# A change to a kernel

A Trainium2 kernel in raw Bass. Each change is traced through the code before it is run; then its result is given, and at the end why.

## The kernel

This version passes the check below. Parts that the changes do not touch are left out, as marked.

~~~python
from contextlib import ExitStack
import numpy as np
import concourse.bass as bass
from concourse import mybir
ALU = mybir.AluOpType
ACT = mybir.ActivationFunctionType
F32 = mybir.dt.float32
BF16 = mybir.dt.bfloat16
F32R = mybir.dt.float32r
U32 = mybir.dt.uint32
AX_X = mybir.AxisListType.X
P = 128
T = 2048
NT = T // P
CH = 512
NC_ = T // CH
TPC = CH // P
EPS = 1e-5
HEADS = 16
HD = P // HEADS
E0, H0, TOP0 = 8, 256, 2
DI, DS, DCONV, DTR = 256, 16, 4, 8
# ... lines 23 to 31 left out
        self.sem, self.n = sem, 0
# ... lines 33 to 40 left out
class Core:
# ... lines 42 to 47 left out
    def sem(self, name):
        self.stage_sems.append(self.nc.alloc_semaphore(name=name))
        return self.stage_sems[-1]
    def sb(self, name, shape, dt=F32):
        return self.ctx.enter_context(self.nc.sbuf_tensor(name, shape, dt))
    def keep_busy(self, bank, count):
        for _ in range(count):
            self.nc.tensor.matmul(self.ps[:, bank, 0:P], self.ident[:], self.ident[:], start=True, stop=True)
# ... lines 56 to 61 left out
class SplitRows:
    def __init__(self, core, ctx, tag, units, width, weights=None):
        nc = core.nc
        self.core = core
# ... lines 66 to 75 left out
    def round_weight(self, u, weight):
        self.core.nc.scalar.copy(self.w_high[:, u, :], weight).then_inc(self.w_rounded, 1)
    def cut_weight(self, dve, u, weight):
        dve.wait_ge(self.w_rounded, u + 1)
        self.core.nc.vector.tensor_tensor(self.w_low[:, u, :], weight, self.w_high[:, u, :].bitcast(F32),
# ... lines 81 to 86 left out
    def matmul(self, bank, u, cols, chunk):
        nc = self.core.nc
        nc.tensor.matmul(bank, self.w_high[:, u, cols], self.x_high[:, chunk], start=True, stop=False)
        nc.tensor.matmul(bank, self.w_low[:, u, cols], self.x_high[:, chunk], start=False, stop=False)
        return nc.tensor.matmul(bank, self.w_high[:, u, cols], self.x_low[:, chunk], start=False, stop=True)
class FourWeights:
    PIECES = 1 + E1 // 4
    def __init__(self, core):
        self.core = core
# ... lines 96 to 105 left out
    def round_off(self, act, i):
        if i == 0:
            self.core.loaded(act, "sh_up", "w_up1")
        weight, high, _ = self.part(i)
        self.core.nc.scalar.copy(high, weight).then_inc(self.rounded, 1)
    def take_rest(self, dve, i):
        weight, high, low = self.part(i)
        dve.wait_ge(self.rounded, i + 1)
        self.core.nc.vector.tensor_tensor(low, weight, high.bitcast(F32), ALU.subtract).then_inc(self.split, 1)
class ChunkNorm:
    def __init__(self, core, name, banks, early=0, early_bank=None, gain=None, shift=None):
        self.core, self.src, self.out, self.outT = core, core.x, core.xn, core.xnT
# ... lines 118 to 120 left out
        def sb(n, shape):
            return core.sb(f"{name}_{n}", shape)
# ... lines 123 to 129 left out
        sem, name = self.core.sem, self.name
# ... lines 131 to 164 left out
    def turn(self, pe, c):
        nc, core = self.core.nc, self.core
        if c and c < self.early:
            pe.wait_ge(self.T_ready, c)
        for k in range(TPC):
            pe.wait_ge(self.normed, c * TPC + k + 1)
            last = nc.tensor.transpose(self.bank(c)[:, k * P:(k + 1) * P], self.out[:, c * TPC + k, :], core.ident[:])
        last.then_inc(self.turned, 1)
    def copy_turned(self, act, c):
# ... lines 174 to 176 left out
        if self.high is not None:
            nc.scalar.copy(self.high[:, cols], self.bank(c))
        if self.gain is None:
            nc.scalar.copy(self.outT[:, cols], self.bank(c)).then_inc(self.T_ready, 1)
# ... lines 181 to 220 left out
def softmax_attention(core, ln, following):
# ... lines 222 to 235 left out
    UNITS = HEADS * NT
    TAIL = UNITS - LAG_S
    TAIL_BANKS, EARLY_OUT_BANK, LAST_TILES = (6, 4, 5, 0, 1, 2), 3, 3
    OUT_UNITS = range(UNITS - 2 * NC_ + 1, UNITS)
    VROWS = 2 * HD
    with ExitStack() as ctx:
        def sb(name, shape, dt=F32):
            return ctx.enter_context(nc.sbuf_tensor(name, shape, dt))
# ... lines 244 to 480 left out
        def _(pe):
# ... lines 482 to 540 left out
            def tail_score(n):
# ... lines 542 to 547 left out
                if n in (3, 5):
                    pe.wait_ge(max_done, 2 * UNITS - 1 + n // 5)
# ... lines 550 to 556 left out
            def project_out(n):
                g, first = n // 2, n % 2 * (TPC // 2)
                if n == 0:
# ... lines 560 to 562 left out
                    pe.wait_ge(max_done, 2 * UNITS)
# ... lines 564 to 623 left out
            for m in range(TAIL, UNITS):
# ... lines 625 to 630 left out
            weigh_values(UNITS - 2)
            weigh_values(UNITS - 1)
# ... lines 633 to 644 left out
        def _(act):
            def first_k(c):
                cols = slice(c * CH, (c + 1) * CH)
                act.wait_ge(k_found, c + 1)
                nc.scalar.copy(parts[:, 1, 0, cols], core.ps[:, K_BANK[c], :]).then_inc(k_first, 1)
            def second_k(c):
                cols = slice(c * CH, (c + 1) * CH)
                act.wait_ge(k_rest, c + 1)
                nc.scalar.copy(parts[:, 1, 1, cols], whole[1][:, cols]).then_inc(k_second, 1)
            def first_q(c):
                cols = slice(c * CH, (c + 1) * CH)
                act.wait_ge(q_found, c + 1)
                if c:
                    nc.scalar.mul(whole[0][:, cols], core.ps[:, Q_BANK[c], :], SCALE).then_inc(q_whole, 1)
                    act.wait_ge(q_whole, c)
                    nc.scalar.copy(parts[:, 0, 0, cols], whole[0][:, cols]).then_inc(q_first, 1)
                else:
                    nc.scalar.mul(parts[:, 0, 0, cols], core.ps[:, Q_BANK[c], :], SCALE).then_inc(q_first, 1)
            def second_q(c):
                cols = slice(c * CH, (c + 1) * CH)
                act.wait_ge(q_rest, c + 1)
                nc.scalar.copy(parts[:, 0, 1, cols], whole[0][:, cols]).then_inc(q_second, 1)
# ... lines 667 to 686 left out
            for g in range(NC_):
                act.wait_ge(v_found, g + 1)
                nc.scalar.copy(v_all[:, g * TPC:(g + 1) * TPC, :],
# ... lines 690 to 698 left out
            def evacuate(head):
# ... lines 700 to 702 left out
                nc.scalar.copy(o_sb[:], core.ps[:, O_BANK, :]).then_inc(evacuated, 1)
# ... lines 704 to 713 left out
            for m in range(TAIL, UNITS):
# ... lines 715 to 840 left out
def experts_top2(core, tag, ln, following, scan):
    side = core.four_weights
    nc, w = core.nc, core.w
    NH = H0 // P
    LAST = NC_ * E0
    UP, DOWN, SCORES, SCRATCH = 0, 4, 6, 7
    with ExitStack() as ctx:
        def sb(name, shape, dt=F32):
            return ctx.enter_context(nc.sbuf_tensor(f"{tag}_{name}", shape, dt))
# ... lines 850 to 861 left out
        hidden = [sb(f"hidden{i}", [P, NH, CH]) for i in range(2)]
# ... lines 863 to 869 left out
        down_done = core.sem(f"{tag}_down")
# ... lines 871 to 887 left out
        def _(pe):
# ... lines 889 to 896 left out
            def up(n):
                c, e = n // E0, n % E0
                cols = slice(c * CH, (c + 1) * CH)
                if e == 0:
                    pe.wait_ge(ln.x_cut, c + 1)
                if c == 0:
                    pe.wait_ge(cut.w_cut, e + 1)
                for half in range(NH):
                    if n:
                        pe.wait_ge(hidden_done, NH * (n - 1) + half + 1)
                    for k in range(2):
                        col = (k * NH + half) * P
                        cut.matmul(core.ps[:, UP + 2 * half + k, :], e, slice(col, col + P), cols).then_inc(up_done, 1)
            def down(n):
# ... lines 911 to 914 left out
                for k in range(TPC):
                    for half in range(NH):
                        last = nc.tensor.matmul(core.ps[:, DOWN + n % 2, k * P:(k + 1) * P],
                                                hidden[n % 2][:, half, k * P:(k + 1) * P], w["w3"][:, e, half, :],
                                                start=half == 0, stop=half == NH - 1)
                last.then_inc(down_done, 1)
# ... lines 921 to 923 left out
            up(0)
            for n in range(1, LAST):
                c, e = n // E0, n % E0
                up(n)
# ... lines 928 to 945 left out
            down(LAST - 1)
            core.keep_busy(UP, 10)
        @block.scalar
        def _(act):
# ... lines 950 to 964 left out
            for n in range(LAST):
# ... lines 966 to 988 left out
        def _(dve):
            line = core.dve_line
            def multiply(n):
                for half in range(NH):
# ... lines 993 to 995 left out
                    if n >= 2 and half == 0:
                        dve.wait_ge(down_done, n - 1)
                    nc.vector.tensor_tensor(hidden[n % 2][:, half, :], gate[half][:], core.ps[:, UP + 2 * half + 1, :],
                                            ALU.mult).then_inc(hidden_done, 1)
            def add(n):
                c, e = n // E0, n % E0
                dve.wait_ge(down_done, n + 1)
                for k in range(TPC):
# ... lines 1004 to 1007 left out
                    nc.vector.scalar_tensor_tensor(out=xs, in0=core.ps[:, DOWN + n % 2, k * P:(k + 1) * P],
# ... lines 1009 to 1046 left out
            for n in range(LAST):
# ... lines 1048 to 1080 left out
            add(LAST - 1)
            dve.wait_ge(added, LAST * TPC)
# ... lines 1083 to 1089 left out
def selective_scan(core, early_ctx, ln, following):
# ... lines 1091 to 1142 left out
    UNITS = DS * ND
# ... lines 1144 to 1166 left out
    def copy_merged(act):
        act.wait_ge(merged, 1)
        nc.scalar.copy(w_delta[:].rearrange("p d n -> p (d n)"), core.ps[:, FIRST_BANK, :]).then_inc(merged_copied, 1)
# ... lines 1170 to 1206 left out
    def copy_bc(act, c):
        act.wait_ge(xp_done, c + 1)
        bank = core.ps[0:96, XP_BANK if c else FIRST_BANK, :]
        nc.scalar.copy(bc[c % 2][:], bank).then_inc(full_copied, 1)
        nc.scalar.copy(full[c % 2][:], bank).then_inc(full_copied, 1)
    def open_sync(sp):
        store_b(sp, 0)
    def rest(ctx):
        def sb(name, shape, dt=F32):
            return ctx.enter_context(nc.sbuf_tensor(f"s_{name}", shape, dt))
# ... lines 1217 to 1305 left out
        def _(pe):
# ... lines 1307 to 1333 left out
            def add_up(c, s, d):
# ... lines 1335 to 1337 left out
                nc.tensor.matmul(core.ps[:, Y_BANK + d, :], core.ident[:], hc[d][:],
# ... lines 1339 to 1394 left out
        def _(act):
# ... lines 1396 to 1425 left out
            def set_skip(d):
                nc.scalar.activation(skip[:, d, :], core.ident[:], ACT.Identity,
                                     scale=w["Dp"][:, d:d + 1]).then_inc(skip_set, 1)
            def save(c, s):
                g = c * DS + s
                act.wait_ge(scanned, (g + 1) * ND)
                nc.scalar.copy(state[:, s, :], h[g % 2][:, :, CH - 1]).then_inc(saved, 1)
# ... lines 1433 to 1575 left out
def linear_attention(core, ln, following, next_stage):
# ... lines 1577 to 1580 left out
    with ExitStack() as ctx:
        def sb(name, shape, dt=F32):
            return ctx.enter_context(nc.sbuf_tensor(f"l_{name}", shape, dt))
# ... lines 1584 to 1637 left out
        def _(pe):
# ... lines 1639 to 1649 left out
            def turn_k(c):
                pe.wait_ge(k_exp, c + 1)
                for k in range(TPC):
                    last = nc.tensor.transpose(core.ps[:, K_BANK[c], k * P:(k + 1) * P], tile_of(keT, c * TPC + k),
                                               core.ident[:])
                last.then_inc(k_turned, 1)
            def turn_q(g):
                pe.wait_ge(q_exp, TPC * (g + 1))
                for k in range(TPC):
                    last = nc.tensor.transpose(core.ps[:, QT_BANK[g], k * P:(k + 1) * P], q_tok[:, g * TPC + k, :],
                                               core.ident[:])
# ... lines 1661 to 1670 left out
            nc.tensor.transpose(core.ps[:, G_BANK, 0:P], w["Wv1"][:], core.ident[:]).then_inc(wv_turned, 1)
# ... lines 1672 to 1701 left out
        def _(act):
# ... lines 1703 to 1714 left out
            def copy_k(c):
                act.wait_ge(k_turned, c + 1)
                nc.scalar.copy(k_tok[:, c * TPC:(c + 1) * TPC, :],
                               core.ps[:, K_BANK[c], :].rearrange("p (k d) -> p k d", d=P)).then_inc(k_copied, 1)
            def copy_q(g):
                act.wait_ge(q_turned, g + 1)
                nc.scalar.copy(qT[:, g * CH:(g + 1) * CH], core.ps[:, QT_BANK[g], :]).then_inc(q_copied, 1)
            core.act_line.after(act, nc.scalar.activation(warm[:], core.one[:], ACT.Exp))
            act.wait_ge(wv_turned, 1)
            nc.scalar.copy(wvT[:], core.ps[:, G_BANK, 0:P]).then_inc(wv_copied, 1)
            ln.copy_turned(act, NC_ - 1)
            act.wait_ge(vo_done, 1)
            nc.scalar.copy(w_vo[:], core.ps[:, MIX_BANK, 0:P]).then_inc(vo_copied, 1)
# ... lines 1728 to 1766 left out
                                                   op0=ALU.mult, op1=ALU.add).then_inc(added, 1)
            ln.stat_rows(dve, NC_ - 1)
            rate_k(0)
            ln.norm_rows(dve, NC_ - 1)
            rate_k(1)
            rate_q(0)
            rate_k(2)
            rate_q(1)
            rate_k(3)
            dve.wait_ge(k_rated, NC_)
            nc.vector.tensor_reduce(k_max[:], k_maxima[:], AX_X, ALU.max, negate=True).then_inc(kmax_done, 1)
            rate_q(2)
            rate_q(3)
            sum_q(0)
            sum_q(1)
            dve.wait_ge(k_exp, NC_)
            line.after(dve, nc.vector.tensor_reduce(k_sum[:], k_sums[:], AX_X, ALU.add))
            line.after(dve, nc.vector.reciprocal(k_sum[:], k_sum[:]))
            sum_q(2)
            sum_q(3)
            dve.wait_ge(g_done, 1)
            nc.vector.tensor_copy(gathered[:], core.ps[:, G_BANK, 0:P]).then_inc(g_copied, 1)
            dve.wait_ge(mix_done, 1)
            nc.vector.tensor_scalar(mixed[:], core.ps[:, MIX_BANK, 0:P], k_sum[:], SCALE, ALU.mult,
                                    ALU.mult).then_inc(mixed_ready, 1)
            dve.wait_ge(bias_added, NT)
            add(0)
            dve.wait_ge(added, TPC)
            following.stat_rows(dve, 0)
            add(1)
            following.norm_rows(dve, 0)
            add(2)
            add(3)
            dve.wait_ge(added, NT)
            next_stage.open_vector(dve)
class FourChosen:
    def __init__(self, open_sync, open_gpsimd, open_tensor, open_scalar, open_vector, rest):
        self.open_sync, self.open_gpsimd, self.open_tensor = open_sync, open_gpsimd, open_tensor
        self.open_scalar, self.open_vector, self.rest = open_scalar, open_vector, rest
def experts_top4(core, ctx, tag, ln, following, weights):
    nc, w = core.nc, core.w
    PAIRS = E1 // 2
    UNITS = PAIRS + 1
    PG = E1 // GROUPS
    SETS, P_RING = 3, 6
    DOWN, SCRATCH = 2 * SETS, 2 * SETS + 1
    LAST = NC_ * UNITS
    def sb(name, shape, dt=F32):
        return ctx.enter_context(nc.sbuf_tensor(f"{tag}_{name}", shape, dt))
    cut = SplitRows(core, ctx, tag, UNITS, 2 * P, weights)
    xnT = core.xnT
    ln.high, ln.low = cut.x_high, cut.x_low
    EARLY = following.early if following else 0
    scores = sb("scores", [P, NT, E1])
    choice = sb("choice", [P, NT, E1])
    tmp_scores = sb("tmp_scores", [P, NT, E1])
    top8 = sb("top8", [P, NT, 8])
    keep = sb("keep", [P, TPC, E1])
    gt, eq, nth, sel = (sb(n, [P, TPC, E1]) for n in ("gt", "eq", "nth", "sel"))
    above, room, total = (sb(n, [P, TPC]) for n in ("above", "room", "total"))
    hi, lo = (sb(n, [P, TPC * GROUPS, 2]) for n in ("hi", "lo"))
    g_best, g_next, g_low, g_rank = (sb(n, [P, TPC * GROUPS]) for n in ("g_best", "g_next", "g_low", "g_rank"))
    g_beats, g_ties = (sb(n, [P, TPC, GROUPS, GROUPS]) for n in ("g_beats", "g_ties"))
    probs = sb("probs", [P, NT, E1])
    probsT = sb("probsT", [E1, CH])
    spread = [sb(f"spread{i}", [P, CH]) for i in range(P_RING)]
    gate = [sb(f"gate{i}", [P, CH]) for i in range(SETS)]
    hidden = [sb(f"hidden{i}", [P, CH]) for i in range(SETS)]
    warm = sb("warm", [P, 1])
    pd = nc.dram_tensor(f"{tag}_probs_dram", (NC_, E1, CH), F32).ap()
    scored = core.sem(f"{tag}_scored")
    tanh_done = core.sem(f"{tag}_tanh")
    probs_ready = core.sem(f"{tag}_probs_ready")
    probs_turned = core.sem(f"{tag}_probs_turned")
    probs_copied = core.sem(f"{tag}_probs_copied")
    probs_stored = core.sem(f"{tag}_probs_stored")
    spread_loaded = [core.sem(f"{tag}_spread_loaded{i}") for i in range(P_RING)]
    up_done = core.sem(f"{tag}_up")
    gate_done = core.sem(f"{tag}_gate")
    scaled = core.sem(f"{tag}_scaled")
# ... lines 1847 to 1852 stand in the diff
        sp.wait_ge(added, c + 1)
        sp.dma_start(core.out[0, c * CH:(c + 1) * CH].rearrange("(t p) d -> p t d", p=P),
                     core.x[:, c * TPC:(c + 1) * TPC, :]).then_inc(core.out_stored, 16)
    def score(pe, c):
        pe.wait_ge(ln.T_ready, c + 1)
        if c:
            pe.wait_ge(ln.x_cut, c + 1)
        bank = SCRATCH if c else DOWN
        for k in range(TPC):
            last = nc.tensor.matmul(core.ps[:, bank, k * E1:(k + 1) * E1], tile_of(xnT, c * TPC + k),
                                    w["gate1"][:], start=True, stop=True)
        last.then_inc(scored, 1)
    def turn_probs(pe, c):
        pe.wait_ge(probs_ready, c + 1)
        if c == 0:
            pe.wait_ge(ln.x_cut, 1)
        for k in range(TPC):
            last = nc.tensor.transpose(core.ps[0:E1, SCRATCH, k * P:(k + 1) * P], probs[:, c * TPC + k, :],
                                       core.ident[:])
        last.then_inc(probs_turned, 1)
    def up(pe, g):
        c, u = g // UNITS, g % UNITS
        cols = slice(c * CH, (c + 1) * CH)
        if g >= SETS:
            pe.wait_ge(hidden_done, g - SETS + 1)
        if u == 0:
            pe.wait_ge(ln.x_cut, c + 1)
        for k in range(2):
            cut.matmul(core.ps[:, 2 * (g % SETS) + k, :], u, slice(k * P, (k + 1) * P), cols).then_inc(up_done, 1)
    def down(pe, g):
        c, u = g // UNITS, g % UNITS
        pe.wait_ge(hidden_done, g + 1)
        if u == 0 and c == 0:
# ... lines 1886 to 1898 stand in the diff
        nc.scalar.activation(scores[:, c * TPC:(c + 1) * TPC, :],
                             core.ps[:, bank, 0:TPC * E1].rearrange("p (t e) -> p t e", e=E1),
                             ACT.Tanh, scale=0.5).then_inc(tanh_done, 1)
    def silu(act, g):
        u = g % UNITS
        act.wait_ge(up_done, 2 * g + 1)
        if g >= SETS:
            act.wait_ge(hidden_done, g - SETS + 1)
        nc.scalar.activation(gate[g % SETS][0:rows_of(u), :], core.ps[0:rows_of(u), 2 * (g % SETS), :],
                             ACT.Silu).then_inc(gate_done, 1)
    def copy_probs(act, c):
        act.wait_ge(probs_turned, c + 1)
        if c:
            act.wait_ge(probs_stored, 16 * c)
        nc.scalar.copy(probsT[:], core.ps[0:E1, SCRATCH, :]).then_inc(probs_copied, 1)
    line = core.dve_line
    def multiply(dve, g):
        c, u = g // UNITS, g % UNITS
        rows = slice(0, rows_of(u))
        dve.wait_ge(gate_done, g + 1)
        if u:
            m = c * PAIRS + u - 1
            dve.wait_ge(spread_loaded[m % P_RING], 32 * (m // P_RING + 1))
            nc.vector.tensor_tensor(gate[g % SETS][:], gate[g % SETS][:], spread[m % P_RING][:],
                                    ALU.mult).then_inc(scaled, 1)
            dve.wait_ge(scaled, m + 1)
        dve.wait_ge(up_done, 2 * g + 2)
        if g >= SETS:
            dve.wait_ge(down_done, g - SETS + 1)
# ... lines 1928 to 1934 stand in the diff
    def rate_groups(dve, c):
        part = slice(c * TPC, (c + 1) * TPC)
        if c == 0:
            core.loaded(dve, "e_bias", "earlier")
        dve.wait_ge(tanh_done, c + 1)
        line.after(dve, nc.vector.tensor_scalar(scores[:, part, :], scores[:, part, :], 0.5, 0.5, ALU.mult, ALU.add))
        line.after(dve, nc.vector.tensor_tensor(choice[:, part, :], scores[:, part, :],
                                                w["e_bias"][:].unsqueeze(1).to_broadcast([P, TPC, E1]), ALU.add))
        quads = choice[:, part, :].rearrange("p t (g i k) -> p (t g) i k", g=GROUPS, k=2)
        line.mark(nc.vector.tensor_tensor(hi[:], quads[:, :, :, 0], quads[:, :, :, 1], ALU.max))
        line.after(dve, nc.vector.tensor_tensor(lo[:], quads[:, :, :, 0], quads[:, :, :, 1], ALU.min))
        line.mark(nc.vector.tensor_tensor(g_best[:], hi[:, :, 0], hi[:, :, 1], ALU.max))
        line.mark(nc.vector.tensor_tensor(g_next[:], hi[:, :, 0], hi[:, :, 1], ALU.min))
        line.after(dve, nc.vector.tensor_tensor(g_low[:], lo[:, :, 0], lo[:, :, 1], ALU.max))
        line.after(dve, nc.vector.tensor_tensor(g_next[:], g_next[:], g_low[:], ALU.max))
        line.after(dve, nc.vector.tensor_tensor(g_best[:], g_best[:], g_next[:], ALU.add))
    def rank_groups(dve, c):
        best = g_best[:].rearrange("p (t g) -> p t g", g=GROUPS)
        other = best.unsqueeze(2).to_broadcast([P, TPC, GROUPS, GROUPS])
        mine = best.unsqueeze(3).to_broadcast([P, TPC, GROUPS, GROUPS])
        line.mark(nc.vector.tensor_tensor(g_beats[:], other, mine, ALU.is_gt))
        line.after(dve, nc.vector.tensor_tensor(g_ties[:], other, mine, ALU.is_equal))
        earlier = w["earlier"][:].unsqueeze(1).to_broadcast([P, TPC, GROUPS * GROUPS])
        ties = g_ties[:].rearrange("p t g h -> p t (g h)")
        line.after(dve, nc.vector.tensor_tensor(ties, ties, earlier, ALU.mult))
        line.after(dve, nc.vector.tensor_tensor(g_beats[:], g_beats[:], g_ties[:], ALU.add))
        line.after(dve, nc.vector.tensor_reduce(g_rank[:], g_beats[:].rearrange("p t g h -> p (t g) h"), AX_X,
                                                ALU.add))
        line.after(dve, nc.vector.tensor_scalar(g_rank[:], g_rank[:], float(TOPG), None, ALU.is_lt))
    def find_best(dve, c):
        part = slice(c * TPC, (c + 1) * TPC)
        line.after(dve, nc.vector.tensor_tensor(
            tmp_scores[:, part, :].rearrange("p t (g k) -> p (t g) k", g=GROUPS),
            choice[:, part, :].rearrange("p t (g k) -> p (t g) k", g=GROUPS),
            g_rank[:].unsqueeze(2).to_broadcast([P, TPC * GROUPS, PG]), ALU.mult))
        for t in range(c * TPC, (c + 1) * TPC):
            line.mark(nc.vector.max(top8[:, t, :], tmp_scores[:, t, :]))
        line.wait(dve)
        kth = top8[:, part, TOP1 - 1:TOP1].to_broadcast([P, TPC, E1])
        line.mark(nc.vector.tensor_tensor(gt[:], tmp_scores[:, part, :], kth, ALU.is_gt))
        line.after(dve, nc.vector.tensor_tensor(eq[:], tmp_scores[:, part, :], kth, ALU.is_equal))
    def select(dve, c):
        line.mark(nc.vector.tensor_tensor_scan(out=nth[:].rearrange("p t e -> p (t e)"),
                                               data0=keep[:].rearrange("p t e -> p (t e)"),
                                               data1=eq[:].rearrange("p t e -> p (t e)"),
                                               initial=0.0, op0=ALU.mult, op1=ALU.add))
        line.after(dve, nc.vector.tensor_reduce(above[:], gt[:], AX_X, ALU.add))
        line.after(dve, nc.vector.tensor_scalar(room[:], above[:], -1.0, float(TOP1), ALU.mult, ALU.add))
        line.after(dve, nc.vector.tensor_tensor(nth[:], nth[:], room[:].unsqueeze(2).to_broadcast([P, TPC, E1]),
                                                ALU.is_le))
        line.after(dve, nc.vector.tensor_tensor(nth[:], nth[:], eq[:], ALU.mult))
        line.after(dve, nc.vector.tensor_tensor(sel[:], gt[:], nth[:], ALU.add))
    def weigh(dve, c):
        part = slice(c * TPC, (c + 1) * TPC)
        line.after(dve, nc.vector.tensor_tensor(gt[:], scores[:, part, :], sel[:], ALU.mult))
        line.after(dve, nc.vector.tensor_reduce(total[:], gt[:], AX_X, ALU.add))
        line.after(dve, nc.vector.tensor_scalar(total[:], total[:], 1e-20, 1.0 / SCALING, ALU.add, ALU.mult))
        line.after(dve, nc.vector.reciprocal(total[:], total[:]))
        nc.vector.tensor_tensor(probs[:, part, :], gt[:], total[:].unsqueeze(2).to_broadcast([P, TPC, E1]),
                                ALU.mult).then_inc(probs_ready, 1)
    def place_spread(sp, m):
        c, pair = m // PAIRS, m % PAIRS
        for i in range(2):
            sp.dma_start(spread[m % P_RING][i * I1:(i + 1) * I1, :],
                         pd[c, 2 * pair + i:2 * pair + i + 1, :].to_broadcast([I1, CH])).then_inc(
                             spread_loaded[m % P_RING], 16)
    def store_probs(sp, c):
        sp.wait_ge(probs_copied, c + 1)
        sp.dma_start(pd[c], probsT[:]).then_inc(probs_stored, 16)
        sp.wait_ge(probs_stored, 16 * (c + 1))
    def open_sync(sp, first):
        store_probs(sp, 0)
        for m in range(first):
            place_spread(sp, m)
    def open_gpsimd(pool):
        ln.root(pool, 1)
    def open_tensor(pe, freed=None, count=0):
        core.loaded(pe, "gate1", "w_down1", "sh_down")
        ln.turn(pe, 0)
        score(pe, 0)
        for g in range(SETS):
            if freed is not None and g == SETS - 1:
                pe.wait_ge(freed, count)
            up(pe, g)
        pe.wait_ge(tanh_done, 1)
        core.keep_busy(DOWN, 4)
        turn_probs(pe, 0)
        core.keep_busy(DOWN, 9)
        pe.wait_ge(probs_copied, 1)
        ln.turn(pe, 1)
        if freed is not None:
            core.keep_busy(DOWN, 9)
    def open_scalar(act):
        ln.copy_turned(act, 0)
        core.act_line.after(act, nc.scalar.activation(warm[:], core.one[:], ACT.Silu))
        tanh(act, 0)
        for g in range(SETS):
            silu(act, g)
        copy_probs(act, 0)
        ln.copy_turned(act, 1)
    def open_vector(dve):
        line.after(dve, nc.vector.memset(keep[:], 1.0))
        line.mark(nc.vector.memset(keep[:, :, 0:1], 0.0))
        ln.cut_rows(dve, 0)
        rate_groups(dve, 0)
        rank_groups(dve, 0)
        find_best(dve, 0)
        select(dve, 0)
        weigh(dve, 0)
        multiply(dve, 0)
        ln.stat_rows(dve, 1)
        ln.norm_rows(dve, 1)
        ln.cut_rows(dve, 1)
    def rest(with_opening):
        block = ctx.enter_context(nc.Block())
        @block.sync
        def _(sp):
            if with_opening:
                open_sync(sp, P_RING)
            else:
                for m in range(OPEN_PAIRS, P_RING):
                    place_spread(sp, m)
            for c in range(NC_):
                if c:
                    store_probs(sp, c)
                for m in range(c * PAIRS, (c + 1) * PAIRS):
                    if m >= P_RING:
                        sp.wait_ge(scaled, m - P_RING + 1)
                        place_spread(sp, m)
                if c and not following:
                    store_out(sp, c - 1)
            if not following:
                store_out(sp, NC_ - 1)
        @block.gpsimd
        def _(pool):
            if following:
                following.set_power(pool)
            if with_opening:
                open_gpsimd(pool)
            for g in range(LAST):
                c, u = g // UNITS, g % UNITS
                if u == 7 and c + 2 < NC_:
                    ln.root(pool, c + 2)
                if c + 1 == NC_ and u in range(2, 2 + EARLY):
                    following.root(pool, u - 2)
        @block.tensor
        def _(pe):
            if with_opening:
                open_tensor(pe)
            for g in range(LAST):
                c, u = g // UNITS, g % UNITS
                if g == 1:
                    score(pe, 1)
                if u == 7 and c + 1 < NC_:
                    turn_probs(pe, c + 1)
                if u == 8 and c + 2 < NC_:
                    pe.wait_ge(probs_copied, c + 2)
                    ln.turn(pe, c + 2)
                if u == 0 and c and c + 1 < NC_:
                    score(pe, c + 1)
                if c + 1 == NC_ and u in range(5, 5 + EARLY):
# ... lines 2096 to 2104 stand in the diff
        def _(act):
            if with_opening:
# ... lines 2107 to 2112 stand in the diff
                    tanh(act, 1)
                if u == 0 and c:
                    copy_probs(act, c)
                if u == 1 and c and c + 1 < NC_:
                    ln.copy_turned(act, c + 1)
                if u == 2 and c and c + 1 < NC_:
# ... lines 2119 to 2124 stand in the diff
                open_vector(dve)
            for g in range(LAST):
                c, u = g // UNITS, g % UNITS
                if g:
                    multiply(dve, g)
                if u == 0 and c:
                    add(dve, c - 1)
                if c + 1 < NC_:
                    if u == 1:
                        rate_groups(dve, c + 1)
                    elif u == 2:
                        rank_groups(dve, c + 1)
                    elif u == 3:
                        find_best(dve, c + 1)
                    elif u == 4:
                        select(dve, c + 1)
                    elif u == 5:
                        dve.wait_ge(probs_ready, c + 1)
                        weigh(dve, c + 1)
                if c + 2 < NC_:
                    if u == 6:
                        ln.stat_rows(dve, c + 2)
                    elif u == 7:
                        ln.norm_rows(dve, c + 2)
                    elif u == 8:
                        ln.cut_rows(dve, c + 2)
                if c + 1 == NC_:
                    if u in range(3, 3 + EARLY):
                        following.norm_rows(dve, u - 3)
                    if u in range(2, 2 + EARLY):
                        dve.wait_ge(added, u - 1)
                        following.stat_rows(dve, u - 2)
            add(dve, NC_ - 1)
            dve.wait_ge(added, NC_)
    return FourChosen(open_sync, open_gpsimd, open_tensor, open_scalar, open_vector, rest)
def gated_linear_attention(core, ln, following):
    nc, w = core.nc, core.w
    HALVES, HT = 2, NT // 2
    HCOLS = T // HALVES
    MASKED = LEVELS - 2
    RING, RING_BANK = 4, 4
    ITEMS = [(name, c) for name in ("lg", "q", "g1", "v", "gate") for c in range(NC_)] + [("mix", 0)]
    EARLY = 2 * NC_
    NUMBER = {item: n for n, item in enumerate(ITEMS)}
    STEPS = [(level, s) for level in range(1, LEVELS + 1) for s in range(HALVES)]
    with ExitStack() as ctx:
        def sb(name, shape, dt=F32):
            return ctx.enter_context(nc.sbuf_tensor(f"g_{name}", shape, dt))
        xnT = core.xnT
        q_raw = sb("q_raw", [P, T])
        qd = sb("qd", [P, T])
        kd = sb("kd", [P, T])
        f = sb("f", [P, T])
        spans = [f[:]] + [sb(f"span{n}", [P, T >> n])[:] for n in range(1, LEVELS + 1)]
        v = sb("v", [P, NT, P])
        gate = sb("gate", [P, NT, P])
        att = sb("att", [P, NT, P])
        att_cols = att[:].rearrange("p n t -> p (n t)")
        g1T = sb("g1T", [P, T])
        k_tok = sb("k_tok", [P, NT, P])
        states = sb("states", [P, NT, P])
        tanh = k_tok[:].rearrange("p n d -> p (n d)")
        o_gated, o_T = core.xn, q_raw
        stats = sb("stats", [P, NT, 6])
        mv = sb("mv", [P, NT, 2])
        veps = sb("veps", [P, NT])
        power = sb("power", [P, TPC])
        rstd = sb("rstd", [P, NT])
        centre = sb("centre", [P, P])
        gained = sb("gained", [P, P])
        mixed = sb("mixed", [P, P])
        proj = core.sem("g_proj")
        proj_used = core.sem("g_proj_used")
        f_made = core.sem("g_f_made")
        k_made = core.sem("g_k_made")
        centred = core.sem("g_centred")
        gain_done = core.sem("g_gain_done")
        span_made = core.sem("g_span_made")
        q_grown = core.sem("g_q_grown")
        k_grown = core.sem("g_k_grown")
# ... lines 2205 to 2250 left out
        def _(pe):
            core.loaded(pe, "W_in", "W_g1", "W_g2", "W_out")
            def project(n):
# ... lines 2254 to 2267 left out
                elif name in ("lg", "g1", "q"):
                    weight = {"lg": w["W_in"][:, 2 * P:3 * P], "q": w["W_in"][:, P:2 * P], "g1": w["W_g1"][:]}[name]
                    last = nc.tensor.matmul(bank, weight, xnT[:, cols], start=True, stop=True)
                else:
                    src, weight = (xnT, w["W_in"][:, 0:P]) if name == "v" else (g1T, w["W_g2"][:])
                    for k in range(TPC):
                        last = nc.tensor.matmul(bank[:, k * P:(k + 1) * P], tile_of(src, c * TPC + k), weight,
# ... lines 2275 to 2300 left out
            def turn_k(g):
# ... lines 2302 to 2304 left out
                for k in range(TPC):
                    last = nc.tensor.transpose(core.ps[:, 4 + g % 2, k * P:(k + 1) * P], tile_of(kd, g * TPC + k),
                                               core.ident[:])
# ... lines 2308 to 2329 left out
            def turn_o(g):
# ... lines 2331 to 2333 left out
                for k in range(TPC):
                    last = nc.tensor.transpose(core.ps[:, 4 + g % 2, k * P:(k + 1) * P], o_gated[:, g * TPC + k, :],
                                               core.ident[:])
# ... lines 2337 to 2383 left out
        def _(act):
            core.loaded(act, "ln_w", "W_out")
            def use(n):
# ... lines 2387 to 2393 left out
                elif name == "g1":
                    ins = nc.scalar.copy(g1T[:, cols], src)
                elif name == "v":
                    ins = nc.scalar.copy(v[:, c * TPC:(c + 1) * TPC, :], by_tile)
                elif name == "gate":
                    ins = nc.scalar.activation(gate[:, c * TPC:(c + 1) * TPC, :], by_tile, ACT.Tanh, scale=0.5)
                elif name == "mix":
                    ins = nc.scalar.copy(mixed[:], src[:, 0:P])
# ... lines 2402 to 2404 left out
            def take_corner(level, s):
# ... lines 2406 to 2409 left out
                for b in range(P // (2 * half)):
                    first = 2 * half * b
                    nc.scalar.copy(att[first:first + half, s * HT:(s + 1) * HT, first + half:first + 2 * half],
# ... lines 2413 to 2425 left out
            def copy_k(g):
                act.wait_ge(turned, g + 1)
                nc.scalar.copy(k_tok[:, g * TPC:(g + 1) * TPC, :],
                               core.ps[:, 4 + g % 2, :].rearrange("p (k d) -> p k d", d=P)).then_inc(k_copied, 1)
            def copy_o(g):
                act.wait_ge(o_turned, g + 1)
                nc.scalar.copy(o_T[:, g * CH:(g + 1) * CH], core.ps[:, 4 + g % 2, :]).then_inc(o_copied, 1)
# ... lines 2433 to 2437 left out
        def _(dve):
# ... lines 2439 to 2441 left out
            nc.vector.tensor_scalar(centre[:], core.ident[:], -1.0 / P, None, ALU.add).then_inc(centred, 1)
# ... lines 2443 to 2448 left out
            def take_first(c):
                dve.wait_ge(level_done, c + 1)
                nc.vector.tensor_tensor(att[:, c * TPC:(c + 1) * TPC, :],
                                        core.ps[:, c, :].rearrange("p (k d) -> p k d", d=P),
                                        core.ident[:].unsqueeze(1).to_broadcast([P, TPC, P]),
# ... lines 2454 to 2545 left out
WEIGHTS = {
# ... lines 2547 to 2576 left out
    "w_down1": ("L1_ffn_down_proj", lambda a: a.reshape(E1 // 2, 2, P, I1).transpose(1, 3, 0, 2).reshape(2 * I1, E1 // 2, P)),
    "sh_up": (("L1_ffn_shared_gate_w", "L1_ffn_shared_up_w"), lambda g, u: np.pad(np.stack([g, u], 0), ((0, 0), (0, I1), (0, 0))).transpose(2, 0, 1)),
    "sh_down": ("L1_ffn_shared_down_w", lambda a: a.T),
# ... lines 2580 to 2596 left out
def stack(nc, x, out, weights, ident, stages):
    with ExitStack() as ctx:
        core = Core(nc, ctx)
        core.ps = ctx.enter_context(nc.psum_tensor("ps", [P, 8, CH], F32))
        core.x = core.sb("x_res", [P, NT, P])
        core.xn = core.sb("xn", [P, NT, P])
        core.xnT_wide = core.sb("xnT", [P, LEFT + T])
        core.xnT = core.xnT_wide[:, LEFT:]
        core.ident = core.sb("ident", [P, P])
        core.one = core.sb("one", [P, 1])
        core.o_zeroed = core.sem("o_zeroed")
        ident_in, out_stored = core.sem("ident_in"), core.sem("out_stored")
        core.ident_in, core.x_in = ident_in, [core.sem(f"x_in{c}") for c in range(NC_)]
# ... lines 2610 to 2619 left out
        core.loaded = loaded
        core.load_weights = load_weights
# ... lines 2622 to 2629 left out
        core.out, core.out_stored = out, out_stored
        with nc.Block() as block:
# ... lines 2632 to 2635 left out
            def _(sp):
                for c in range(NC_):
                    sp.dma_start(core.x[:, c * TPC:(c + 1) * TPC, :],
                                 x[0, c * CH:(c + 1) * CH].rearrange("(t p) d -> p t d", p=P)).then_inc(core.x_in[c], 16)
                    if c == 0:
                        sp.dma_start(core.ident[:], ident).then_inc(ident_in, 16)
        core.stage_sems = []
        core.four_weights = None
# ... lines 2644 to 2684 left out
def kernel(**inputs):
# ... lines 2686 to 2694 left out
    ident = given("ident_dram", np.eye(P, dtype=np.float32))
# ... lines 2696 to 2701 left out
    stack(nc, x, out, aps, ident, STAGES)
    r = run_bass_kernel_spmd(nc, [arrays], core_ids=[0])
    return r.results[0]["out_dram"]
~~~

## The check

Each version is built for the chip and then run in the instruction-level simulator with its race detector on. The run must end, and the outputs must be finite and agree with the reference within bounds. A version can fail by a data race, a semaphore race, a deadlock, NaN or inf, wrong values, a read of memory that it has not written, or a refusal by the build. The simulator fills memory that was never written with NaN and refuses most reads of bytes that still belong to an earlier tile. The race detector takes semaphore waits and drains, with what follows from them, as order. Queue order serves between TensorE's matmuls and transposes, except in the row-tile case below; on another engine it does not order a compute instruction's write after an earlier compute instruction's read, whatever the distance. It also counts as data races, when nothing orders them, two engines on one PSUM bank and 32-partition quadrant, reads included; two matmuls from different row tiles of one tiling mode into one bank and quadrant; and two Pool instructions in which different Q7 cores both read or both write the same 16 partitions, the cores being counted from each operand's start partition. A wait on an engine's compute instruction covers its earlier compute instructions. Most reads of SBUF or PSUM bytes last written under another tensor's name are refused, padding included.

## Change 1, to the kernel above

~~~diff
--- before.py
+++ after.py
@@ -1847,6 +1847,9 @@
     hidden_done = core.sem(f"{tag}_hidden")
     down_done = core.sem(f"{tag}_down")
     added = core.sem(f"{tag}_added")
+    sum_copied = core.sem(f"{tag}_sum_copied")
+    sum_turned = core.sem(f"{tag}_sum_turned")
+    sumT = sb("sumT", [P, CH])
     def rows_of(u):
         return P if u else I1
     def store_out(sp, c):
@@ -1886,13 +1889,19 @@
             pe.wait_ge(tanh_done, 1)
         elif u == 0:
             pe.wait_ge(added, c)
+        weight = w["w_down1"][:, u - 1, :] if u else w["sh_down"][:]
+        nc.tensor.matmul(core.ps[:, DOWN, :], weight, hidden[g % SETS][0:rows_of(u), :],
+                         start=u == 0, stop=u == UNITS - 1).then_inc(down_done, 1)
+    def turn_sum(pe, c):
+        pe.wait_ge(sum_copied, c + 1)
         for k in range(TPC):
-            weight = w["w_down1"][:, u - 1, :] if u else w["sh_down"][:]
-            last = nc.tensor.matmul(core.ps[:, DOWN, k * P:(k + 1) * P],
-                                    hidden[g % SETS][0:rows_of(u), k * P:(k + 1) * P], weight,
-                                    start=u == 0 and k == 0,
-                                    stop=u == UNITS - 1 and k == TPC - 1)
-        last.then_inc(down_done, 1)
+            last = nc.tensor.transpose(core.ps[:, DOWN, k * P:(k + 1) * P], sumT[:, k * P:(k + 1) * P], core.ident[:])
+        last.then_inc(sum_turned, 1)
+    def copy_sum(act, c):
+        act.wait_ge(down_done, (c + 1) * UNITS)
+        if c:
+            act.wait_ge(sum_turned, c)
+        nc.scalar.copy(sumT[:], core.ps[:, DOWN, :]).then_inc(sum_copied, 1)
     def tanh(act, c):
         act.wait_ge(scored, c + 1)
         bank = SCRATCH if c else DOWN
@@ -1928,7 +1937,7 @@
         nc.vector.tensor_tensor(hidden[g % SETS][rows, :], gate[g % SETS][rows, :],
                                 core.ps[rows, 2 * (g % SETS) + 1, :], ALU.mult).then_inc(hidden_done, 1)
     def add(dve, c):
-        dve.wait_ge(down_done, (c + 1) * UNITS)
+        dve.wait_ge(sum_turned, c + 1)
         xs = core.x[:, c * TPC:(c + 1) * TPC, :]
         nc.vector.tensor_tensor(xs, xs, core.ps[:, DOWN, :].rearrange("p (k d) -> p k d", d=P),
                                 ALU.add).then_inc(added, 1)
@@ -2096,9 +2105,13 @@
                     if u == 5:
                         pe.wait_ge(probs_copied, NC_)
                     following.turn(pe, u - 5)
+                if u == 0 and c:
+                    up(pe, g + SETS)
+                    turn_sum(pe, c - 1)
                 down(pe, g)
-                if g + SETS < LAST:
+                if g + SETS < LAST and not (u == 0 and c):
                     up(pe, g + SETS)
+            turn_sum(pe, NC_ - 1)
             if following:
                 core.keep_busy(0, 10)
         @block.scalar
@@ -2107,6 +2120,8 @@
                 open_scalar(act)
             for g in range(LAST):
                 c, u = g // UNITS, g % UNITS
+                if u == 0 and c:
+                    copy_sum(act, c - 1)
                 if g >= SETS:
                     silu(act, g)
                 if g == SETS:
@@ -2119,6 +2134,7 @@
                     tanh(act, c + 1)
                 if c + 1 == NC_ and u in range(6, 6 + EARLY):
                     following.copy_turned(act, u - 6)
+            copy_sum(act, NC_ - 1)
         @block.vector
         def _(dve):
             if with_opening:
~~~

### Trace

**Step 1. The hunks in order.**
- Hunk 1 (1847) adds semaphores `sum_copied` and `sum_turned`, and the SBUF tensor `sumT` [P, CH] F32, 2 KiB per partition.
- Hunk 2 (1886) makes `down` one matmul per unit into bank DOWN = 6, with weight stationary and hidden moving. It adds `turn_sum` (PE: sumT to DOWN) and `copy_sum` (ScalarE: DOWN to sumT).
- Hunk 3 (1928) makes `add` wait on `sum_turned` rather than `down_done`.
- Hunk 4 (2096), PE loop: at u == 0 with c > 0, `up(g + SETS)` moves ahead of `turn_sum(c - 1)` and `down(g)`. A final `turn_sum(NC_ - 1)` follows the loop.
- Hunk 5 (2107), ScalarE loop: `copy_sum(c - 1)` goes at the head of trip u == 0, c > 0.
- Hunk 6 (2119), ScalarE: a final `copy_sum(NC_ - 1)`.

**Step 2. Constants.** P = 128, CH = 512, TPC = 4, NC_ = 4, SETS = 3, DOWN = 6, SCRATCH = 7. E1 is not printed. UNITS = E1 // 2 + 1. The weight layout `reshape(E1 // 2, 2, P, I1)` gives 2 * I1 rows, and `rows_of` gives P rows for u > 0 against `gate[...][:]` over P partitions, so I1 = 64.

**Step 3. Is the new matmul legal and is its value right?** Stationary `w["w_down1"][:, u - 1, :]` is [128, 128] and moving `hidden[g % SETS][0:128, :]` is [128, 512]. For u = 0 they are [64, 128] and [64, 512]. The output is `weight.T @ hidden`, [128 features, 512 tokens], 2 KiB, exactly one bank. That is the transpose of the old result, and the four 128-column transposes turn it back into token rows, matching `rearrange("p (k d) -> p k d")` in `add`. `start=u == 0` clears the whole bank once, and units 1 onward accumulate. `down_done` still rises by one per unit, so `(c + 1) * UNITS` keeps its meaning. The shapes and the arithmetic hold.

**Step 4. Does bank 6 have an unordered pair?** `copy_sum(c)` reads after `down_done >= (c + 1) * UNITS`. `turn_sum(c)` writes after `sum_copied >= c + 1`. `add(c)` reads after `sum_turned >= c + 1`. The next chunk's `down` writes after `pe.wait_ge(added, c)`. In chunk 0, `pe.wait_ge(tanh_done, 1)` covers the early score in DOWN. The transposes overwrite, and the Trainium skill's PSUM page says `first_mm` clears a bank's bits, so a following `start=True` at u = 0 is clean. The chain is complete on this bank.

**Step 5. Is sumT written and reused safely?** The only writer is `nc.scalar.copy(sumT[:], ...)`, covering all 512 columns and 128 partitions. Its first reader waits `sum_copied >= 1`. The second copy waits `sum_turned >= 1`, so the write follows the earlier read. Nothing reads sumT unwritten. The SBUF total cannot be formed from the printed lines, and growth is 2 KiB.

**Step 6. Does the moved `up` meet its waits?** At g = UNITS (c = 1, u = 0) `up(g + 3)` waits `hidden_done >= g + 1`, from `multiply(g)`. That needs `silu(g)`, which on ScalarE now follows `copy_sum(0)`. `copy_sum(0)` needs `down(g - 1)`, earlier on PE than trip g. Within trip g alone there is no cycle, because `add(0)` comes after `multiply(g)` on VectorE and is not needed by `up`.

**Step 7. Does anything on PE before `down(g - 1)` need ScalarE work that now sits behind `copy_sum`?** The PE loop holds:
`if u == 8 and c + 2 < NC_: pe.wait_ge(probs_copied, c + 2)`, then `ln.turn(pe, c + 2)`, both before `down(pe, g)` of that trip.
For c = 0 this is at g = 8 and asks `probs_copied >= 2`. The opening's `copy_probs(act, 0)` supplies 1. The second increment is `copy_probs(act, 1)`, issued only by `if u == 0 and c: copy_probs(act, c)` at ScalarE trip g = UNITS. Its place relative to `copy_sum(0)` must be run.

**Step 8. How large is UNITS?** Trip u = 8 must exist for chunk 2 ever to be turned, so UNITS >= 9. In the passing code `copy_probs(act, 1)` came after `silu(act, UNITS)`, which waits for `up(UNITS)`, issued after `down(UNITS - 3)`. For g = 8's wait to be met, UNITS - 3 <= 7, so UNITS <= 10. The `quads` view splits E1 in groups of `(i k)` with i = 0, 1 and k = 2, so E1 is a multiple of 4 and PAIRS is even. UNITS = 9 and E1 = 16 follow. The case UNITS = 10 would not alter the next step.

**Step 9. Run the two queues at this point.**
PE: trips 0 to 7 issue `down(0)` to `down(7)`, so `down_done` reaches 8. `turn_probs(1)` is at u = 7. Trip 8 stops at `probs_copied >= 2`, with the count at 1. `down(8)` is behind this wait.
ScalarE: trips 3 to 8 run the silus. Trip 9 has c = 1, u = 0 and begins with `copy_sum(act, 0)`, whose first line is `act.wait_ge(down_done, 9)`. The count is 8. `silu(9)` and `copy_probs(act, 1)` are behind it.
PE therefore waits for ScalarE's `copy_probs(1)`, which waits behind ScalarE's wait for PE's `down(8)`. Neither count has another source: only `down` increments `down_done`, and only `copy_probs` increments `probs_copied`.

**Step 10. Could order before the change show this cycle was absent?** Previously trip 9 on ScalarE was `silu(9)`, needing `up(9)`, issued after `down(6)`, and `hidden_done >= 7`; then `copy_probs(1)`, needing `turn_probs(1)` at u = 7 and `probs_stored >= 16`. None of these required `down(8)`. The old `add(0)` waited for `down_done >= 9`, but on VectorE after `multiply(9)`, with no part in `probs_copied`. The new wait alone closes the loop.

**Step 11. The remaining places.** At the end, `copy_sum(3)` waits `down_done >= 36`, `turn_sum(3)` then waits `sum_copied >= 4`, and `add(3)` waits `sum_turned >= 4`. That tail orders properly and `keep_busy(0, 10)` comes after it. The final `copy_sum` adds no cycle. It is never reached.

**Step 12. Weighing.** The new matmul, its bank hand-offs and sumT hold on the printed lines. The cycle at PE trip 8 and ScalarE trip 9 depends on no timing and occurs on every schedule, in the first chunk of this stage. No earlier race is visible. The forecast is that the run stops with PE waiting on `probs_copied >= 2` and ScalarE waiting on `down_done >= 9`.

Verdict before the run: it deadlocks (chance of passing: 3 in 100).

### Result

The version deadlocked.

~~~text
DeadlockException: Deadlock detected!
simulate(): machine quiescent with 11 timeline(s) still parked — deadlock:
  Core 0: ACT waits for PE, PE waits for ACT.
  Core 0: ACT is stuck at I-18444 (TensorCopy, kernel.py:1904): y1_down (Sem173) is 8 and must be >= 9. PE I-18098 (Matmult, kernel.py:1893) would add 1, but comes 5 instructions after I-18089, where PE is stuck; 27 more instructions would add to it.
  Core 0: PE is stuck at I-18089 (EventSemaphore, just before kernel.py:171): y1_probs_copied (Sem154) is 1 and must be >= 2. ACT I-18450 (TensorCopy, kernel.py:1922) would add 1, but comes 4 instructions after I-18444, where ACT is stuck; 2 more instructions would add to it.
  Core 0: DVE is stuck at I-18691 (TensorTensor, kernel.py:187): ln_m1_T_ready (Sem161) is 2 and must be >= 3. ACT I-18456 (TensorCopy, kernel.py:180) would add 1, but comes 8 instructions after I-18444, where ACT is stuck; 1 more instruction would add to it.
  Core 0: SP is stuck at I-17907 (DMACopy, kernel.py:2012): y1
~~~

## Trying a fix

Steps 7 and 9 found this. Sem173 `y1_down`, 8 of 9, is ACT's wait in `copy_sum(0)`; Sem154 `y1_probs_copied`, 1 of 2, is PE's before `down(8)`. `copy_probs(c)` must precede `copy_sum(c - 1)`; the same swap also mends trip 18.

~~~diff
--- before.py
+++ after.py
@@ -2121,6 +2121,4 @@
             for g in range(LAST):
                 c, u = g // UNITS, g % UNITS
-                if u == 0 and c:
-                    copy_sum(act, c - 1)
                 if g >= SETS:
                     silu(act, g)
@@ -2129,4 +2127,5 @@
                 if u == 0 and c:
                     copy_probs(act, c)
+                    copy_sum(act, c - 1)
                 if u == 1 and c and c + 1 < NC_:
                     ln.copy_turned(act, c + 1)
~~~

At trip 9, `silu(9)` needs only `up(9)` from PE trip 6 and `copy_probs(1)` needs `turn_probs(1)` from trip 7, so PE passes to `down(8)`. `copy_sum(0)` then completes, and trip 10 supplies `T_ready` 3 before PE's `score(2)`, `up(12)` and `turn_sum(0)` need it. No count or space changes. Left-out `bank` choices and a race hidden behind the first stop are the remaining risk. Chance of passing: 90 in 100.

The patched version passed the check.

The check found no deadlock, race or wrong value in the patched version, which was not run on a chip. The patch cures the fault by order alone and keeps the whole change. `silu(10)` still stands behind the wait for `down(8)`. `silu(9)` also waits for `hidden_done` >= 7, from `multiply(6)`, but `up(9)` has waited for the same count, so from PE it needs only `up(9)`.

## Why change 1 failed

An engine's stream is in order, so a wait that is not met holds every increment behind it; this comes from the code's waits. Before the change the wait for a chunk's full `down_done` count stood on VectorE in `add`, with no `probs_copied` increment behind it. A chip would be harmed: the Trainium skill's page "Debugging Trainium Hangs" names an unsatisfiable set of semaphore waits as a usual cause of a kernel hang.

The trace in hindsight. The forecast was right, and steps 7 and 9 decided it by running both queues to PE's trip 8 and ScalarE's trip 9.

Step 8 inferred UNITS = 9 because E1's value is not printed; the required 9 in the message confirms it. The message's remaining increments also fit: 8 done, 1 next and 27 more make 36, the figure in step 11. Step 5's open space total is settled for the check, since the version was built and run. Step 4's hand-offs from `copy_sum` onward and step 11's tail were not reached in the failing run; the patched version keeps those lines and passed the check.

To carry over. When a blocking wait is added on an in-order engine, list every increment queued behind it and check that the awaited producer does not itself wait for one of them, directly or through other engines, including waits that stand before the producer in its own trip, as `pe.wait_ge(probs_copied, c + 2)` stands before `down(pe, g)` in trip 8.
